# A change to a kernel

A Trainium2 kernel in raw Bass. Each change is traced through the code before it is run; then its result is given, and at the end why.

## The inputs

From the reference program:

~~~python
kernel_name = 'mk_gnn_resnorm_d4_gnn_r8_9eb4a3'
~~~

The reference program's inputs, by name, type and shape:

~~~text
x: float32 [6250, 64]
src: int32 [200000]
dst: int32 [200000]
edge_attr_64: float32 [200000, 64]
edge_weight: float32 [200000]
L0_gnn_W: float32 [4, 64, 64]
L0_gnn_b: float32 [64]
L1_gnn_u: float32 [32, 64]
L1_gnn_W1: float32 [256, 64]
L1_gnn_b1: float32 [64]
L1_gnn_W2: float32 [192, 64]
L1_gnn_b2: float32 [64]
L2_gnn_gamma: float32 [1]
L3_gnn_W: float32 [64, 64]
L3_gnn_b: float32 [64]
L3_gnn_gamma: float32 [64]
L3_gnn_beta: float32 [64]
L3_gnn_alpha: float32 [64]
~~~

## The kernel

This version passes the check below. Parts that the changes do not touch are left out, as marked.

~~~python
import concourse.bass as bass
from concourse import mybir
from contextlib import ExitStack
NODES, D, EDGES = 6250, 64, 200000
P = 128
CHUNKS = 8
SLAB = CHUNKS * P
RING = 4
SLABS = -(-EDGES // (SLAB * RING)) * RING
TURNS = SLABS // RING
COLS = SLABS * CHUNKS
NP = 6400
DUMP = NP - P
ALIGN = 32
WINDOWS = DUMP // ALIGN + 1
BLK, SUB = 1280, 320
BLOCKS = NP // BLK
PUB = BLK // 2
TILES = PUB // P
PASSES = ("degree", "plain", "plain", "plain", "mlp", "plain")
HI = -(-NODES // P)
KEYS = 512
DTILES = NP // P
BATCH = 4
GROUPS = -(-NP * HI // (KEYS * BATCH)) * BATCH
SETS = -(-GROUPS // P)
QUAD = 4
KCOLS = COLS + QUAD
FAR = 4096.0
HALF, QUART = HI * P // 2, HI * P // 16
EPS_LN, EPS_H = 1e-5, 1e-7
class Steps:
    def __init__(self):
        self.base = 0
    def stage(self, turns, *names):
        base, n = self.base, len(names)
        self.base += turns * n
        return lambda turn, name: turn * n + (base + (names.index(name) + 1 if name else 0))
def gnn_kernel(nc, xT, src, dst, weight, eaT, consts, counts, small, mats, gamma_h, out):
    BF16, F16 = mybir.dt.bfloat16, mybir.dt.float16
    F32, I32 = mybir.dt.float32, mybir.dt.int32
    ALU = mybir.AluOpType
    ACT = mybir.ActivationFunctionType
    AX = mybir.AxisListType.X
    RMAX = bass.bass_isa.ReduceOp.max
    ds = bass.ds
    ctx = ExitStack()
    with ctx:
        def sb(name, shape, dt=F32):
            return ctx.enter_context(nc.sbuf_tensor(name, shape, dt))
        def sem(name):
            return ctx.enter_context(nc.semaphore(name))
        X = sb("X", [D, NP])
        ACC_full = sb("ACC", [P, NP])
        ACC = ACC_full[0:D, :]
        T12 = sb("T12", [P, 2 * NP])
        T1, T2 = T12[0:D, 0:NP], T12[0:D, NP:2 * NP]
        QW = T12[:, 0:WINDOWS * D]
        NORM_full = sb("NORM", [P, NP])
        NORM = NORM_full[0:D, :]
        DINV = sb("DINV", [D, NP])
# ... lines 62 to 68 left out
        WORK = sb("WORK", [P, 8192])
# ... lines 70 to 74 left out
        S = [WORK[0:D, i * BLK:(i + 1) * BLK] for i in range(6)]
# ... lines 76 to 82 left out
        nmx = WORK[:, 5000:5000 + SLABS]
        bi = WORK[:, 5200:5200 + SLABS].bitcast(I32)
        bf = WORK[:, 5400:5400 + SLABS]
        top = WORK[:, 5600:5601]
        topx = WORK[:, 5601:5602]
        topi = WORK[:, 5602:5603].bitcast(I32)
        lists = T12[:, 0:5 * KCOLS].rearrange("p (k c) -> p k c", k=5)
        key, low, wa, wb, wc = (T12[:, i * KCOLS:i * KCOLS + COLS] for i in range(5))
        gbase = T12[:, 7860:7860 + GROUPS]
        iota_h = T12[:, 8480:8480 + KEYS // 2].bitcast(F16)
        hot = T12[:, 8740:8740 + QUAD * KEYS // 2].bitcast(BF16).rearrange("p (s n) -> p s n", s=QUAD)
        planes = T12[:, 9764:9764 + QUAD * 4 * P // 2].bitcast(BF16).rearrange("p (s k n) -> p s k n", s=QUAD, k=4)
        q_key = T12[:, 11600:11600 + QUAD]
        q_low = T12[:, 11604:11604 + 3 * QUAD].rearrange("p (k c) -> p k c", k=3)
        q_wc = T12[:, 11616:11616 + QUAD]
        counts_out = ACC_full[:, 0:BATCH * KEYS].bitcast(BF16).rearrange("p (s n) -> p s n", s=2)
        dense_out = WORK[:, 0:2 * BATCH * KEYS].rearrange("p (s b n) -> p s b n", s=2, b=BATCH)
        ranges_sb = WORK[0:1, 4200:4200 + SETS * P * 4].bitcast(I32)
        kmax, kmin, mA, mB = (ACC_full[:, i * COLS:(i + 1) * COLS] for i in range(4))
        tri, one_sq, colno, farno = (T12[:, 11000:11128], T12[:, 11128:11256], NORM_full[:, 0:COLS], NORM_full[:, COLS:2 * COLS])
        rg = T12[:, 11300:11300 + 8 * 2 * SETS]
        g_lo, g_hi, g_n, g_off, g_first, g_last, g_tot, g_set = (rg[:, i * SETS:(i + 1) * SETS] for i in range(8))
        g_int = T12[:, 11500:11500 + SETS].bitcast(I32)
        rg_i = T12[:, 11400:11400 + 4 * SETS].bitcast(I32).rearrange("p (q k) -> p q k", k=4)
        src_f = NORM_full[:, 2 * COLS:3 * COLS]
        src_t = NORM_full[:, 3 * COLS:4 * COLS].bitcast(I32)
        iota_f = WORK[:, 5700:5700 + KEYS]
        part = WORK[:, 0:COLS // 2].bitcast(BF16)
        aw_sb = T12[:, 0:4 * (HALF // 2)].rearrange("p (s n) -> p s n", s=4)
        lt = WORK[:, 5000:5000 + 2 * D].rearrange("p (s f) -> p s f", s=2)
        cst = sb("cst", [P, 2 * P + 5 * D])
        ident, iota = cst[:, 0:P], cst[:, P:2 * P]
# ... lines 115 to 123 left out
        LA = WORK[0:D, 6 * BLK:6 * BLK + D]
        LT = WORK[0:D, 6 * BLK + D:6 * BLK + 2 * D]
        banks = ctx.enter_context(nc.psum_tensor("banks", [P, 8, 512], F32))
        A4 = banks[0:D, 0:4, 0:SUB]
        B4 = banks[0:D, 4:8, 0:SUB]
        table = nc.dram_tensor("table", [NP, D], F32).ap()
        ranges_dram = nc.dram_tensor("ranges", [SETS * P, 4], I32).ap()
        dense_w = nc.dram_tensor("dense_w", [GROUPS * KEYS, P], F32).ap()
        dense_c = nc.dram_tensor("dense_c", [P, GROUPS * KEYS], BF16).ap()
        qtable = nc.dram_tensor("qtable", [NP, D], F32).ap()
# ... lines 134 to 147 left out
        ea_loaded = [sem(f"ea_loaded{u}") for u in range(2)]
        turned_ready = sem("turned_ready")
        ohT_ready = sem("ohT_ready")
        z_ready = sem("z_ready")
        zsum_ready = sem("zsum_ready")
        h_ready = sem("h_ready")
        range_step = sem("range_step")
        ranges_stored, ranges_loaded = sem("ranges_stored"), sem("ranges_loaded")
        quad_taken = sem("quad_taken")
        wc_begun, wc_taken = sem("wc_begun"), sem("wc_taken")
        low_ready = [sem(f"low_ready{v}") for v in range(QUAD)]
        third_ready = [sem(f"third_ready{v}") for v in range(QUAD)]
        pair_ready = [sem(f"pair_ready{v}") for v in range(QUAD)]
        pair_free = [sem(f"pair_free{v}") for v in range(QUAD)]
        group_copied = sem("group_copied")
        batch_stored = sem("batch_stored")
        batches_free = sem("batches_free")
        tile_loaded = [sem(f"tile_loaded{u}") for u in range(4)]
        rows_taken = sem("rows_taken")
        tile_used = sem("tile_used")
        sweep_done = sem("sweep_done")
# ... lines 169 to 172 left out
        published = sem("published")
        q_loaded = sem("q_loaded")
        steps = Steps()
        at_setup = Steps().stage(1, "float", "pad", "negated", "slab_max", "all_max", "base_int", "base",
                                 "base_row", "base_float", "rel", "top", "all_top", "top_int", "round_count", "padded")
        at_range = Steps().stage(1, "low_i", "low", "hi_i", "hi", "key", "far", "neg", "part_a", "wa", "rest_a", "part_b", "wc",
                                 "wb", "kmax", "kmin", "positive", "last", "farno", "gbase", "iota",
                                 *[f"{n}{q}" for q in range(SETS) for n in ("below", "meets", "number", "hi", "distance", "lo")],
                                 "lo_pos", "lo_min", "one", "hi_one", "n", "n_up", "n_int", "n_quads", "quads", "before", "total", "tot", "set0",
                                 *[f"set{q}" for q in range(1, SETS)], "off_a", "first", "end", "four", "delta",
                                 "int0", "int1", "int2")
        at_deg = steps.stage(BLOCKS, "deg1", "deg0", "root0", "root1", "norm", "dinv")
        at_cheb = [steps.stage(1, "scaled", "done") for _ in range(3)]
        LN = ("mean", "centred", "squared", "var", "std", "inverse", "out")
        at_ln0 = steps.stage(BLOCKS, "product", "sum", *LN)
        at_c = steps.stage(1, "c1", "c1b", "c2", "c2b")
        at_P = steps.stage(2 * BLOCKS, "product")
        at_Q = steps.stage(2 * BLOCKS, "product")
        at_ln1 = steps.stage(BLOCKS, "product", "relu", "sum", *LN)
        at_m = []
        for _ in range(2):
# ... lines 194 to 209 left out
        def barrier(eng, n):
            eng.drain().then_inc(stage_done, 1)
            eng.wait_ge(stage_done, 5 * n)
        def begin(eng, at, i):
            if at(i, None):
                eng.wait_ge(node_step, at(i, None))
        def blk(t, i):
            return t[:, ds(i * BLK, BLK)]
        def sub(t, i, j):
            return t[:, ds(i * BLK + j * SUB, SUB)]
        def four(t):
            return t.rearrange("p (j n) -> p j n", j=4)
        def blk4(t, i):
            return four(blk(t, i))
        def quads_of(eng, g, n):
            bounds = ((0, GROUPS * COLS), (1, GROUPS * COLS), (-QUAD * GROUPS * COLS, COLS))
            return [eng.value_load(ranges_sb[0:1, ds(g * 4 + k, 1)], min_val=bounds[k][0], max_val=bounds[k][1]) for k in range(n)]
        def column_of(eng, q, delta):
            return nc.s_assert_within(eng.snap(q * QUAD + delta), 0, COLS - 1, skip_runtime_bounds_check_because="the ranges were made so")
        def slab_no(p, R, r, i, u):
            return (r + R * p) * SLABS + i * RING + u
        block = ctx.enter_context(nc.Block())
        @block.sync
        def _(sp):
            for to, of in ((dst_i, dst), (src_sb[:], src), (w_in, weight), (cst[:], consts), (X[:], xT),
                           (sm[:], small), (mat[:], mats), (gam[:], gamma_h), (colno, counts[:, 0:COLS]),
                           (tri, counts[:, COLS:COLS + P]), (one_sq, counts[:, COLS + P:COLS + 2 * P]),
                           (g_first, counts[:, COLS + 2 * P:COLS + 2 * P + SETS]), (iota_f, counts[:, COLS + 2 * P + SETS:])):
                sp.dma_start(to, of).then_inc(loaded, 16)
            count = [0, 0]
            def end():
                count[0] += 1
                barrier(sp, count[0])
            def publish(k, where):
                sp.wait_ge(rows_ready, 2 * BLOCKS * (k + 1))
                if where is None:
                    pass
                elif where is out:
                    full = NODES // P
                    sp.dma_start(out[0:full * P, :].rearrange("(t p) f -> p t f", p=P), rows[:, 0:full, :]).then_inc(published, 16)
                    sp.dma_start(out[full * P:NODES, :], rows[0:NODES - full * P, full, :]).then_inc(published, 16)
                    count[1] += 32
                else:
                    sp.dma_start(where.rearrange("(t p) f -> p t f", p=P), rows).then_inc(published, 16)
                    count[1] += 16
                if where is not None:
                    sp.wait_ge(published, count[1])
                end()
            sp.wait_ge(range_step, at_range(0, "int2"))
            sp.dma_start(ranges_dram.rearrange("(q p) k -> p q k", p=P), rg_i).then_inc(ranges_stored, 16)
            sp.wait_ge(ranges_stored, 16)
            sp.dma_start(ranges_sb, ranges_dram.rearrange("(a g) k -> a (g k)", a=1)).then_inc(ranges_loaded, 16)
            sp.wait_ge(ranges_loaded, 16)
            end()
            with sp.Fori(0, GROUPS // (2 * BATCH)) as i:
                for u in range(2):
                    sp.wait_ge(group_copied, i * (2 * BATCH) + (u + 1) * BATCH + 2)
                    sp.dma_start(dense_w[ds(i * (2 * BATCH * KEYS) + u * BATCH * KEYS, BATCH * KEYS), :]
                                 .rearrange("(b m j) l -> m b (j l)", b=BATCH, m=P), dense_out[:, u, :, :]).then_inc(batch_stored, 16)
                    sp.dma_start(dense_c[:, ds((i * 2 + u) * (BATCH * KEYS), BATCH * KEYS)], counts_out[:, u, :]).then_inc(batch_stored, 16)
                    sp.wait_ge(batch_stored, i * 64 + (u + 1) * 32)
                    sp.sem_inc(batches_free, 1)
            end()
            R = sp.value_load(rounds_i[0:1, 0:1], min_val=1, max_val=P)
# ... lines 274 to 284 left out
            windows = bass.AP(tensor=row.tensor, offset=row.offset, ap=[[D, P], [ALIGN * D, WINDOWS], [1, D]])
            sp.dma_start(QW.rearrange("p (j f) -> p j f", f=D), windows).then_inc(q_loaded, 16)
            sp.wait_ge(q_loaded, 16)
            end()
            with sp.Fori(0, R) as r:
                with sp.Fori(0, TURNS) as i:
                    for u in range(RING):
                        sp.wait_ge(slabs_free, slab_no(4, R, r, i, u) + 1 + (RING - 2))
                        sp.dma_start(ea_sb[:, u % 2, :], eaT[ds(i * RING + u, 1), :, :].rearrange("a f e -> f (a e)"))\
                          .then_inc(ea_loaded[u % 2], 16)
            end()
            end()
            for l in range(2):
                publish(5 + l, None)
                for sw in range(2):
                    with sp.Fori(0, DTILES // 2) as i:
                        for u in range(4):
                            sp.wait_ge(tile_used, i * 4 + ((2 * l + sw) * 2 * DTILES + u + 1))
                            sp.dma_start(aw_sb[:, u, :], dense_w[0:NP * HI, :].rearrange("(d h) l -> d (h l)", h=HI)[
                                ds(i * (2 * P) + u // 2 * P, P), sw * HALF + u % 2 * (HALF // 2):sw * HALF + (u % 2 + 1) * (HALF // 2)])\
# ... lines 305 to 316 left out
        def _(pool):
            count = [0]
            def end():
                count[0] += 1
                barrier(pool, count[0])
            pool.wait_ge(edges_step, at_setup(0, "slab_max"))
            nc.gpsimd.partition_all_reduce(nmx, nm, P, RMAX).then_inc(edges_step, 1)
            pool.wait_ge(edges_step, at_setup(0, "top"))
            nc.gpsimd.partition_all_reduce(topx, top, P, RMAX).then_inc(edges_step, 1)
            pool.wait_ge(range_step, at_range(0, "wb"))
            nc.gpsimd.partition_all_reduce(kmax, key, P, RMAX).then_inc(range_step, 1)
            nc.gpsimd.partition_all_reduce(kmin, neg, P, RMAX).then_inc(range_step, 1)
            pool.sem_inc(slabs_free, RING)
            pool.sem_inc(transposed, 2)
            for v in range(QUAD):
                pool.sem_inc(pair_free[v], 1)
            pool.sem_inc(pair_ready[QUAD - 1], 1)
            pool.sem_inc(third_ready[QUAD - 1], 1)
            pool.sem_inc(group_copied, 2)
            pool.sem_inc(batches_free, 2)
            pool.sem_inc(tile_used, 4)
            end()
            end()
            R = pool.value_load(rounds_i[0:1, 0:1], min_val=1, max_val=P)
            def gathers(p):
                with pool.Fori(0, R) as r:
                    with pool.Fori(0, TURNS) as i:
                        for u in range(RING):
                            pool.wait_ge(slabs_free, slab_no(p, R, r, i, u) + 1)
                            nc.gpsimd.tensor_copy(idx[:, u, :], src_sb[:, ds((i * RING + u) * CHUNKS, CHUNKS)]).then_inc(idx_ready, 1)
                            pool.wait_ge(idx_ready, slab_no(p - 1, R, r, i, u) + 1)
                            pool.sem_inc(slabs_begun, 1)
                            for c in range(CHUNKS):
                                nc.gpsimd.indirect_dma_start(
                                    out=g_sb[:, u, c * D:(c + 1) * D], out_offset=None, in_=table,
                                    in_offset=bass.IndirectOffsetOnAxis(ap=idx[:, u, c:c + 1], axis=0)).then_inc(gathered[u], 16)
# ... lines 353 to 381 left out
        def _(dve):
            V = nc.vector
            count = [0]
            def end():
                count[0] += 1
                barrier(dve, count[0])
            def did(ins):
                ins.then_inc(node_step, 1)
# ... lines 390 to 421 left out
            def ranges():
                at = lambda name: dve.wait_ge(range_step, at_range(0, name))
                fin = lambda ins: ins.then_inc(range_step, 1)
                fin(V.tensor_scalar(src_t, src_sb[:], P - 1, None, ALU.bitwise_and))
# ... lines 426 to 481 left out
                at("n")
                fin(V.tensor_scalar(g_n, g_n, float(QUAD - 1), None, ALU.add))
                at("n_up")
                fin(V.tensor_copy(g_int, g_n))
                at("n_int")
                fin(V.tensor_scalar(g_int, g_int, QUAD.bit_length() - 1, None, ALU.arith_shift_right))
                at("n_quads")
                fin(V.tensor_copy(g_n, g_int))
                at("total")
                fin(V.tensor_copy(g_tot, banks[:, 1, 0:SETS]))
                fin(V.memset(g_set, 0.0))
                for q in range(1, SETS):
                    at(f"set{q - 1}")
                    fin(V.tensor_tensor(g_set[:, q:q + 1], g_set[:, q - 1:q], g_tot[:, q - 1:q], ALU.add))
                at(f"set{SETS - 1}")
                fin(V.tensor_copy(g_off, banks[:, 0, 0:SETS]))
                at("off_a")
                fin(V.tensor_tensor(g_off, g_off, g_set, ALU.add))
                at("first")
                fin(V.tensor_tensor(g_tot, g_off, g_n, ALU.add))
                fin(V.tensor_scalar(g_hi, g_off, -float(QUAD), None, ALU.mult))
                at("four")
                fin(V.tensor_tensor(g_lo, g_lo, g_hi, ALU.add))
                at("delta")
                for k, v in enumerate((g_off, g_tot, g_lo)):
                    fin(V.tensor_copy(rg_i[:, :, k], v))
            def build_dense():
                with dve.Fori(0, GROUPS) as g:
                    first, past, delta = quads_of(dve, g, 3)
                    with dve.Fori(first, past) as q:
                        now = dve.snap(q + 1, min_val=1, max_val=GROUPS * COLS)
                        col = column_of(dve, q, delta)
                        dve.wait_ge(pair_ready[QUAD - 1], now)
                        V.tensor_copy(q_low, lists[:, 1:4, ds(col, QUAD)])
                        V.tensor_scalar(q_key, lists[:, 0, ds(col, QUAD)], gbase[:, ds(g, 1)], None, ALU.subtract).then_inc(quad_taken, 1)
                        dve.wait_ge(quad_taken, now)
                        for v in range(QUAD):
                            dve.wait_ge(pair_free[v], now)
                            V.tensor_scalar(planes[:, v, 0, :], iota_h[:, 0:P], q_low[:, 0, v:v + 1], None, ALU.is_equal).then_inc(low_ready[v], 1)
                            V.tensor_scalar(hot[:, v, :], iota_h, q_key[:, v:v + 1], None, ALU.is_equal)
                            dve.wait_ge(low_ready[v], now)
                            V.tensor_scalar(planes[:, v, 1, :], planes[:, v, 0, :], q_low[:, 1, v:v + 1], None, ALU.mult)
                            V.tensor_scalar(planes[:, v, 2, :], planes[:, v, 0, :], q_low[:, 2, v:v + 1], None, ALU.mult).then_inc(pair_ready[v], 1)
                end()
            def dense_pass(l):
                V.memset(ACC[:, 2 * HALF:NP], 0.0)
                for sw in range(2):
                    dve.wait_ge(tile_used, 4 + (2 * l + sw + 1) * 2 * DTILES)
                    V.tensor_copy(ACC[:, sw * HALF:(sw + 1) * HALF].rearrange("p (j n) -> p j n", j=8), banks[0:D, :, 0:QUART]).then_inc(sweep_copied, 1)
                end()
            def edge_pass(p, R):
                kind = PASSES[p]
# ... lines 534 to 536 left out
                dve.wait_ge(acc_cleared, p + 1)
                def one_hots(first, slot):
                    for c in range(CHUNKS):
                        last = V.tensor_scalar(oh[:, slot, c, :], iota, roff[:], rel[:, ds(first + c, 1)], ALU.add, ALU.is_equal)
                    last.then_inc(oh_ready, 1)
                with dve.Fori(0, R) as r:
                    dve.wait_ge(round_set, (R + 1) * (2 * p) + r * 2 + 2)
                    one_hots(0, 0)
                    with dve.Fori(0, TURNS) as i:
                        for u in range(RING):
# ... lines 547 to 554 left out
                            dve.wait_ge(slabs_free, n + RING)
                            V.tensor_tensor(ACC[:, ds(pos, P)], ACC[:, ds(pos, P)], banks[0:D, u % 2, 0:P], ALU.add).then_inc(slabs_free, 1)
                    dve.wait_ge(oh_ready, (r + R * p + 1) * (SLABS + 1))
                    V.tensor_scalar(roff[:], roff[:], float(P), None, ALU.add).then_inc(round_set, 1)
                    V.tensor_scalar(pos_i[:], pos_i[:], float(P), float(DUMP), ALU.add, ALU.min).then_inc(round_set, 1)
                end()
            def publish(k, make):
                for i in range(BLOCKS):
                    for u in range(2):
                        dve.wait_ge(transposed, i * 2 + (2 * BLOCKS * k + u + 1))
                        make(i, u, stage[:, u, :], ds(i * BLK + u * PUB, PUB)).then_inc(staged, 1)
                end()
            def scaled(a, b):
                return lambda i, u, to, cols: V.tensor_tensor(to, a[:, cols], b[:, cols], ALU.mult)
            def plain(a):
                return lambda i, u, to, cols: V.tensor_copy(to, a[:, cols])
            def product(at, bias):
                def make(i, u, to, cols):
                    dve.wait_ge(node_step, at(i * 2 + u, "product"))
                    of = banks[0:D, 2 * u:2 * u + 2, 0:SUB]
                    to = to.rearrange("p (j n) -> p j n", j=2)
                    return V.tensor_copy(to, of) if bias is None else V.tensor_scalar(to, of, bias, None, ALU.add)
                return make
            def layer_norm(at, first):
                for i in range(BLOCKS):
                    w = lambda name: dve.wait_ge(node_step, at(i, name))
                    first(i, w)
                    w("mean")
                    did(V.tensor_tensor(blk4(ACC, i), blk4(ACC, i), A4, ALU.subtract))
                    w("std")
                    did(V.reciprocal(S[1], S[1]))
                    w("inverse")
                    did(V.tensor_tensor(blk(X, i), blk(ACC, i), S[1], ALU.mult))
                end()
# ... lines 589 to 592 left out
            R = dve.value_load(rounds_i[0:1, 0:1], min_val=1, max_val=P)
# ... lines 594 to 611 left out
            def first0(i, w):
                w("product")
                did(V.scalar_tensor_tensor(blk4(ACC, i), A4, b0, blk4(X, i), ALU.add, ALU.add))
# ... lines 615 to 624 left out
            def first1(i, w):
                w("relu")
                did(V.tensor_tensor(blk(ACC, i), S[2], blk(X, i), ALU.add))
# ... lines 628 to 771 left out
        def _(act):
            C = nc.scalar
            count = [0]
            def end():
                count[0] += 1
                barrier(act, count[0])
            def did(ins):
                ins.then_inc(node_step, 1)
            def publish(k):
                for i in range(BLOCKS):
                    for u in range(2):
                        act.wait_ge(transposed, i * 2 + (2 * BLOCKS * k + u + 1 + 2))
                        C.activation(rows[:, ds(i * 2 * TILES + u * TILES, TILES), :],
                                     banks[:, 6 + u, 0:TILES * D].rearrange("p (t f) -> p t f", f=D), ACT.Copy).then_inc(rows_ready, 1)
                end()
            def layer_norm(at, first=None):
                for i in range(BLOCKS):
                    w = lambda name: act.wait_ge(node_step, at(i, name))
                    if first:
                        first(i, w)
                    w("centred")
                    did(C.activation(S[0], blk(ACC, i), ACT.Square))
                    w("var")
                    did(C.activation(four(S[1]), B4, ACT.Sqrt, bias=eps_c))
                end()
            end()
            def thirds(g):
                first, past, delta = quads_of(act, g, 3)
                with act.Fori(first, past) as q:
                    now = act.snap(q + 1, min_val=1, max_val=GROUPS * COLS)
                    col = column_of(act, q, delta)
                    act.wait_ge(third_ready[QUAD - 1], now)
                    act.sem_inc(wc_begun, 1)
                    C.activation(q_wc, lists[:, 4, ds(col, QUAD)], ACT.Copy).then_inc(wc_taken, 1)
                    act.wait_ge(wc_taken, now)
                    for v in range(QUAD):
                        act.wait_ge(low_ready[v], now)
                        C.activation(planes[:, v, 3, :], planes[:, v, 0, :], ACT.Copy, scale=q_wc[:, v:v + 1]).then_inc(third_ready[v], 1)
            def groups(i, ends):
                for u in range(2 * BATCH):
                    g = i * (2 * BATCH) + u
                    if not (ends and u == 2 * BATCH - 1):
                        thirds(g + 1)
                    b = u % BATCH
                    _, ended = quads_of(act, g, 2)
                    if b == 0:
                        act.wait_ge(batches_free, i * 2 + (u // BATCH + 1))
                    act.wait_ge(pair_free[QUAD - 1], ended + 1)
                    C.activation(dense_out[:, u // BATCH, b, :], banks[:, u % 2, :], ACT.Copy)
                    C.activation(counts_out[:, u // BATCH, b * KEYS:(b + 1) * KEYS], banks[:, 2 + u % 2, :], ACT.Copy).then_inc(group_copied, 1)
            thirds(0)
            with act.Fori(0, GROUPS // (2 * BATCH) - 1) as i:
                groups(i, False)
            groups(GROUPS // (2 * BATCH) - 1, True)
            end()
            R = act.value_load(rounds_i[0:1, 0:1], min_val=1, max_val=P)
            end()
            for i in range(BLOCKS):
                act.wait_ge(node_step, at_deg(i, "deg0"))
                did(C.activation(S[0], S[0], ACT.Sqrt))
                did(C.activation(S[1], S[1], ACT.Sqrt))
            end()
            for k in range(3):
# ... lines 835 to 842 left out
            with act.Fori(0, R) as r:
                with act.Fori(0, TURNS) as i:
                    for u in range(RING):
                        n = r * SLABS + i * RING + u
                        act.wait_ge(turned_ready, n + 1)
                        C.activation(ohT[:, 0:512], banks[:, 4, :], ACT.Copy)
                        C.activation(ohT[:, 512:1024], banks[:, 5, :], ACT.Copy).then_inc(ohT_ready, 1)
                        act.wait_ge(zsum_ready, n + 1)
                        C.activation(h_sb[:, u % 2, :], h_sb[:, u % 2, :], ACT.Relu).then_inc(h_ready, 1)
            end()
            def first1(i, w):
                w("product")
                did(C.activation(four(S[2]), A4, ACT.Relu, bias=c2))
            layer_norm(at_ln1, first1)
            for l in range(2):
                publish(5 + l)
                for sw in range(2):
                    with act.Fori(0, DTILES // 2) as i:
                        for v in range(2):
                            act.wait_ge(tile_used, i * 4 + ((2 * l + sw) * 2 * DTILES + 2 * v + 2))
                            C.activation(lt[:, v, :], rows[:, ds(i * 2 + v, 1), :], ACT.Copy).then_inc(rows_taken, 1)
                end()
                a1, a2, a3, a4, a5 = at_m[l]
# ... lines 866 to 922 left out
        def _(pe):
            T = nc.tensor
            count = [0]
            def end():
                count[0] += 1
                barrier(pe, count[0])
            def did(ins):
                ins.then_inc(node_step, 1)
            def edge_pass(p, R):
                kind = PASSES[p]
                with pe.Fori(0, R) as r:
                    with pe.Fori(0, TURNS) as i:
                        for u in range(RING):
# ... lines 936 to 938 left out
                            if kind == "mlp":
                                for c in range(CHUNKS):
                                    last = T.transpose(banks[:, 4 + c // 4, c % 4 * P:(c % 4 + 1) * P], oh[:, u % 2, c, :], ident)
                                last.then_inc(turned_ready, 1)
                                pos = pe.value_load(pos_i[0:1, ds(i * RING + u, 1)], min_val=0, max_val=DUMP)
                                pe.wait_ge(ohT_ready, m + 1)
                                pe.wait_ge(ea_loaded[u % 2], (r * (SLABS // 2) + i * (RING // 2) + (u // 2 + 1)) * 16)
                                for c in range(CHUNKS):
                                    z = banks[:, 2 + u % 2, c * D:(c + 1) * D]
                                    T.matmul(z, ohT[:, c * P:(c + 1) * P], QW[:, ds(pos * (D // ALIGN), D)], start=True, stop=False)
                                    last = T.matmul(z, ea_sb[:, u % 2, c * P:(c + 1) * P], W1c, start=False, stop=True)
                                last.then_inc(z_ready, 1)
                                pe.wait_ge(h_ready, m + 1)
                            elif kind == "plain":
                                pe.wait_ge(gathered[u], (((p - 1) * R + r) * TURNS + i + 1) * (16 * CHUNKS))
                            pe.wait_ge(slabs_free, n + 1 + (RING - 2))
                            for c in range(CHUNKS):
                                of = (ones128[:] if kind == "degree" else
                                      (g_sb[:, u, c * D:(c + 1) * D] if kind == "plain" else h_sb[:, u % 2, c * D:(c + 1) * D]))
                                last = T.matmul(banks[0:D, u % 2, 0:P], of, oh[:, u % 2, c, :], start=c == 0, stop=c == CHUNKS - 1)
                            last.then_inc(windows_ready, 1)
                end()
            def build_dense():
                def quad(q, u, begins):
                    now = pe.snap(q + 1, min_val=1, max_val=GROUPS * COLS)
                    for v in range(QUAD):
                        last_v = v == QUAD - 1
                        keys = hot[:, v, :].rearrange("p (m j) -> p j m", j=KEYS // P)
                        pe.wait_ge(pair_ready[v], now + 1 if last_v else now)
                        T.matmul(banks[:, 2 + u, :], planes[:, v, 0, :], hot[:, v, :], start=begins and v == 0, stop=False, skip_group_check=True)
                        pe.wait_ge(third_ready[v], now + 1 if last_v else now)
                        for j in range(KEYS // P):
                            for k in range(3):
                                last = T.matmul(banks[:, u, j * P:(j + 1) * P], keys[:, j, :], planes[:, v, 1 + k, :],
                                                start=begins and v == 0 and j == 0 and k == 0, stop=False, skip_group_check=True)
                        last.then_inc(pair_free[v], 1)
                with pe.Fori(0, GROUPS // 2) as i:
                    for u in range(2):
                        first, past = quads_of(pe, i * 2 + u, 2)
                        pe.wait_ge(group_copied, i * 2 + (u + 1))
                        quad(first, u, True)
                        with pe.If(past > first + 1):
                            with pe.Fori(first + 1, past) as q:
                                quad(q, u, False)
                end()
            def dense_pass(l):
                def tiles(sw, i, first):
                    for u in range(4):
                        if u % 2 == 0:
                            pe.wait_ge(rows_taken, i * 2 + ((2 * l + sw) * DTILES + u // 2 + 1))
                        pe.wait_ge(tile_loaded[u], i * 16 + ((2 * l + sw) * (DTILES // 2) + 1) * 16)
                        for j in range(4):
                            last = T.matmul(banks[0:D, u % 2 * 4 + j, 0:QUART], lt[:, u // 2, :], aw_sb[:, u, j * QUART:(j + 1) * QUART],
                                            start=first and u < 2, stop=False, skip_group_check=True)
                        last.then_inc(tile_used, 1)
                for sw in range(2):
                    if l or sw:
                        pe.wait_ge(sweep_copied, 2 * l + sw)
                    tiles(sw, 0, True)
                    with pe.Fori(1, DTILES // 2) as i:
                        tiles(sw, i, False)
                end()
            def publish(k, before=None):
                for i in range(BLOCKS):
                    for u in range(2):
# ... lines 1004 to 1009 left out
                        for t in range(TILES):
                            last = T.transpose(banks[:, 6 + u, t * D:(t + 1) * D], stage[:, u, t * P:(t + 1) * P], ident[0:D, 0:D])
                        last.then_inc(transposed, 1)
                end()
            def product(at, W):
                def before(i, u):
                    for j in range(2):
                        last = T.matmul(banks[0:D, 2 * u + j, 0:SUB], W, X[:, ds(i * BLK + u * PUB + j * SUB, SUB)], start=True, stop=True)
                    did(last)
                return before
            def times(to, W, of, start=True, stop=True):
                for j in range(4):
                    last = T.matmul(to[:, j, :], W, of(j), start=start, stop=stop)
                return last
            def many(to, i, pairs):
                for j in range(4):
                    for k, (W, a) in enumerate(pairs):
                        last = T.matmul(to[:, j, :], W, sub(a, i, j), start=k == 0, stop=k == len(pairs) - 1)
                return last
            def s_of(k):
                return lambda j: S[k][:, j * SUB:(j + 1) * SUB]
            def layer_norm(at, pairs=None):
                for i in range(BLOCKS):
                    w = lambda name: pe.wait_ge(node_step, at(i, name))
                    if pairs:
                        begin(pe, at, i)
                        did(many(A4, i, pairs))
                    w("sum")
                    did(times(A4, MEAN, lambda j: sub(ACC, i, j)))
                    w("squared")
                    did(times(B4, MEAN, s_of(0)))
                end()
            pe.wait_ge(range_step, at_range(0, "quads"))
            T.matmul(banks[:, 0, 0:SETS], tri, g_n, start=True, stop=True).then_inc(range_step, 1)
            T.matmul(banks[:, 1, 0:SETS], one_sq, g_n, start=True, stop=True).then_inc(range_step, 1)
            end()
            build_dense()
            R = pe.value_load(rounds_i[0:1, 0:1], min_val=1, max_val=P)
# ... lines 1048 to 1103 left out
def kernel(**inputs):
# ... lines 1105 to 1109 left out
    def columns(v, fill):
        padded = np.full(SLABS * SLAB, fill, v.dtype)
        padded[:EDGES] = v
        return np.ascontiguousarray(padded.reshape(COLS, P).T)
# ... lines 1114 to 1148 left out
    aps = {k: nc.dram_tensor("in_" + k, v.shape, mybir.dt.from_np(v.dtype), kind="ExternalInput").ap() for k, v in arrays.items()}
    out = nc.dram_tensor("out", (NODES, D), mybir.dt.float32, kind="ExternalOutput").ap()
# ... lines 1151 to 1154 left out
~~~

## The check

Each version is built for the chip and then run in the instruction-level simulator with its race detector on. The run must end, and the outputs must be finite and agree with the reference within bounds. A version can fail by a data race, a semaphore race, a deadlock, NaN or inf, wrong values, a read of memory that it has not written, or a refusal by the build. The simulator fills memory that was never written with NaN and refuses most reads of bytes that still belong to an earlier tile.

## Change 1, to the kernel above

~~~diff
--- before.py
+++ after.py
@@ -25,6 +25,8 @@
 GROUPS = -(-NP * HI // (KEYS * BATCH)) * BATCH
 SETS = -(-GROUPS // P)
 QUAD = 4
+QRING = 4
+SPAN = 8
 KCOLS = COLS + QUAD
 FAR = 4096.0
 HALF, QUART = HI * P // 2, HI * P // 16
@@ -92,9 +94,7 @@
         iota_h = T12[:, 8480:8480 + KEYS // 2].bitcast(F16)
         hot = T12[:, 8740:8740 + QUAD * KEYS // 2].bitcast(BF16).rearrange("p (s n) -> p s n", s=QUAD)
         planes = T12[:, 9764:9764 + QUAD * 4 * P // 2].bitcast(BF16).rearrange("p (s k n) -> p s k n", s=QUAD, k=4)
-        q_key = T12[:, 11600:11600 + QUAD]
-        q_low = T12[:, 11604:11604 + 3 * QUAD].rearrange("p (k c) -> p k c", k=3)
-        q_wc = T12[:, 11616:11616 + QUAD]
+        quads = T12[:, 11600:11600 + QRING * 5 * QUAD].rearrange("p (s k c) -> p s k c", s=QRING, k=5)
         counts_out = ACC_full[:, 0:BATCH * KEYS].bitcast(BF16).rearrange("p (s n) -> p s n", s=2)
         dense_out = WORK[:, 0:2 * BATCH * KEYS].rearrange("p (s b n) -> p s b n", s=2, b=BATCH)
         ranges_sb = WORK[0:1, 4200:4200 + SETS * P * 4].bitcast(I32)
@@ -102,6 +102,7 @@
         tri, one_sq, colno, farno = (T12[:, 11000:11128], T12[:, 11128:11256], NORM_full[:, 0:COLS], NORM_full[:, COLS:2 * COLS])
         rg = T12[:, 11300:11300 + 8 * 2 * SETS]
         g_lo, g_hi, g_n, g_off, g_first, g_last, g_tot, g_set = (rg[:, i * SETS:(i + 1) * SETS] for i in range(8))
+        g_all, g_allint = T12[:, 11510:11511], T12[:, 11511:11512].bitcast(I32)
         g_int = T12[:, 11500:11500 + SETS].bitcast(I32)
         rg_i = T12[:, 11400:11400 + 4 * SETS].bitcast(I32).rearrange("p (q k) -> p q k", k=4)
         src_f = NORM_full[:, 2 * COLS:3 * COLS]
@@ -154,9 +155,9 @@
         range_step = sem("range_step")
         ranges_stored, ranges_loaded = sem("ranges_stored"), sem("ranges_loaded")
         quad_taken = sem("quad_taken")
-        wc_begun, wc_taken = sem("wc_begun"), sem("wc_taken")
+        quads_begun = sem("quads_begun")
+        quad_used = sem("quad_used")
         low_ready = [sem(f"low_ready{v}") for v in range(QUAD)]
-        third_ready = [sem(f"third_ready{v}") for v in range(QUAD)]
         pair_ready = [sem(f"pair_ready{v}") for v in range(QUAD)]
         pair_free = [sem(f"pair_free{v}") for v in range(QUAD)]
         group_copied = sem("group_copied")
@@ -179,8 +180,8 @@
                                  "wb", "kmax", "kmin", "positive", "last", "farno", "gbase", "iota",
                                  *[f"{n}{q}" for q in range(SETS) for n in ("below", "meets", "number", "hi", "distance", "lo")],
                                  "lo_pos", "lo_min", "one", "hi_one", "n", "n_up", "n_int", "n_quads", "quads", "before", "total", "tot", "set0",
-                                 *[f"set{q}" for q in range(1, SETS)], "off_a", "first", "end", "four", "delta",
-                                 "int0", "int1", "int2")
+                                 *[f"set{q}" for q in range(1, SETS)], "all", "off_a", "first", "end", "four", "delta", "turns",
+                                 "int0", "int1", "int2", "turns_up", "turns_int", "turns_set")
         at_deg = steps.stage(BLOCKS, "deg1", "deg0", "root0", "root1", "norm", "dinv")
         at_cheb = [steps.stage(1, "scaled", "done") for _ in range(3)]
         LN = ("mean", "centred", "squared", "var", "std", "inverse", "out")
@@ -255,7 +256,7 @@
                 if where is not None:
                     sp.wait_ge(published, count[1])
                 end()
-            sp.wait_ge(range_step, at_range(0, "int2"))
+            sp.wait_ge(range_step, at_range(0, "turns_set"))
             sp.dma_start(ranges_dram.rearrange("(q p) k -> p q k", p=P), rg_i).then_inc(ranges_stored, 16)
             sp.wait_ge(ranges_stored, 16)
             sp.dma_start(ranges_sb, ranges_dram.rearrange("(a g) k -> a (g k)", a=1)).then_inc(ranges_loaded, 16)
@@ -330,12 +331,25 @@
             pool.sem_inc(transposed, 2)
             for v in range(QUAD):
                 pool.sem_inc(pair_free[v], 1)
-            pool.sem_inc(pair_ready[QUAD - 1], 1)
-            pool.sem_inc(third_ready[QUAD - 1], 1)
+            pool.sem_inc(quad_used, QRING)
             pool.sem_inc(group_copied, 2)
             pool.sem_inc(batches_free, 2)
             pool.sem_inc(tile_used, 4)
             end()
+            def take(q, g, col):
+                slot = q & (QRING - 1)
+                pool.wait_ge(quad_used, q + 1)
+                pool.sem_inc(quads_begun, 1)
+                nc.gpsimd.tensor_copy(quads[:, ds(slot, 1), 1:5, :].rearrange("p s k c -> p (s k) c"), lists[:, 1:5, ds(col, QUAD)])
+                nc.gpsimd.tensor_tensor(quads[:, ds(slot, 1), 0, :].rearrange("p s c -> p (s c)"), lists[:, 0, ds(col, QUAD)],
+                                        gbase[:, ds(g, 1)].to_broadcast([P, QUAD]), ALU.subtract).then_inc(quad_taken, 1)
+            with pool.Fori(0, GROUPS) as g:
+                first, past, delta = quads_of(pool, g, 3)
+                with pool.Fori(first, past) as q:
+                    take(q, g, column_of(pool, q, delta))
+            _, past = quads_of(pool, GROUPS - 1, 2)
+            for k in range(QRING - 1):
+                take(pool.snap(past + k, min_val=0, max_val=GROUPS * COLS), 0, 0)
             end()
             R = pool.value_load(rounds_i[0:1, 0:1], min_val=1, max_val=P)
             def gathers(p):
@@ -494,6 +508,7 @@
                     at(f"set{q - 1}")
                     fin(V.tensor_tensor(g_set[:, q:q + 1], g_set[:, q - 1:q], g_tot[:, q - 1:q], ALU.add))
                 at(f"set{SETS - 1}")
+                fin(V.tensor_tensor(g_all, g_set[:, SETS - 1:SETS], g_tot[:, SETS - 1:SETS], ALU.add))
                 fin(V.tensor_copy(g_off, banks[:, 0, 0:SETS]))
                 at("off_a")
                 fin(V.tensor_tensor(g_off, g_off, g_set, ALU.add))
@@ -503,25 +518,32 @@
                 at("four")
                 fin(V.tensor_tensor(g_lo, g_lo, g_hi, ALU.add))
                 at("delta")
+                fin(V.tensor_scalar(g_all, g_all, float(QRING - 1 - (SETS * P - GROUPS)), None, ALU.add))
                 for k, v in enumerate((g_off, g_tot, g_lo)):
                     fin(V.tensor_copy(rg_i[:, :, k], v))
+                at("turns")
+                fin(V.tensor_copy(g_allint, g_all))
+                at("turns_up")
+                fin(V.tensor_scalar(g_allint, g_allint, QRING.bit_length() - 1, None, ALU.arith_shift_right))
+                at("turns_int")
+                fin(V.tensor_copy(rg_i[0:1, 0, 3:4], g_allint[0:1, :]))
             def build_dense():
-                with dve.Fori(0, GROUPS) as g:
-                    first, past, delta = quads_of(dve, g, 3)
-                    with dve.Fori(first, past) as q:
-                        now = dve.snap(q + 1, min_val=1, max_val=GROUPS * COLS)
-                        col = column_of(dve, q, delta)
-                        dve.wait_ge(pair_ready[QUAD - 1], now)
-                        V.tensor_copy(q_low, lists[:, 1:4, ds(col, QUAD)])
-                        V.tensor_scalar(q_key, lists[:, 0, ds(col, QUAD)], gbase[:, ds(g, 1)], None, ALU.subtract).then_inc(quad_taken, 1)
+                turns = dve.value_load(ranges_sb[0:1, 3:4], min_val=GROUPS // QRING, max_val=GROUPS * COLS // QRING)
+                with dve.Fori(0, turns) as i:
+                    for s in range(QRING):
+                        now = dve.snap(i * QRING + (s + 1), min_val=1, max_val=GROUPS * COLS)
                         dve.wait_ge(quad_taken, now)
                         for v in range(QUAD):
+                            q_key, q_low, *q_w = (quads[:, s, k, v:v + 1] for k in range(5))
                             dve.wait_ge(pair_free[v], now)
-                            V.tensor_scalar(planes[:, v, 0, :], iota_h[:, 0:P], q_low[:, 0, v:v + 1], None, ALU.is_equal).then_inc(low_ready[v], 1)
-                            V.tensor_scalar(hot[:, v, :], iota_h, q_key[:, v:v + 1], None, ALU.is_equal)
+                            V.tensor_scalar(planes[:, v, 0, :], iota_h[:, 0:P], q_low, None, ALU.is_equal).then_inc(low_ready[v], 1)
+                            last = V.tensor_scalar(hot[:, v, :], iota_h, q_key, None, ALU.is_equal)
                             dve.wait_ge(low_ready[v], now)
-                            V.tensor_scalar(planes[:, v, 1, :], planes[:, v, 0, :], q_low[:, 1, v:v + 1], None, ALU.mult)
-                            V.tensor_scalar(planes[:, v, 2, :], planes[:, v, 0, :], q_low[:, 2, v:v + 1], None, ALU.mult).then_inc(pair_ready[v], 1)
+                            for k in range(3):
+                                last = V.tensor_scalar(planes[:, v, 1 + k, :], planes[:, v, 0, :], q_w[k], None, ALU.mult)
+                            last.then_inc(pair_ready[v], 1)
+                        dve.wait_ge(pair_ready[QUAD - 1], now)
+                        dve.sem_inc(quad_used, 1)
                 end()
             def dense_pass(l):
                 V.memset(ACC[:, 2 * HALF:NP], 0.0)
@@ -795,34 +817,15 @@
                     did(C.activation(four(S[1]), B4, ACT.Sqrt, bias=eps_c))
                 end()
             end()
-            def thirds(g):
-                first, past, delta = quads_of(act, g, 3)
-                with act.Fori(first, past) as q:
-                    now = act.snap(q + 1, min_val=1, max_val=GROUPS * COLS)
-                    col = column_of(act, q, delta)
-                    act.wait_ge(third_ready[QUAD - 1], now)
-                    act.sem_inc(wc_begun, 1)
-                    C.activation(q_wc, lists[:, 4, ds(col, QUAD)], ACT.Copy).then_inc(wc_taken, 1)
-                    act.wait_ge(wc_taken, now)
-                    for v in range(QUAD):
-                        act.wait_ge(low_ready[v], now)
-                        C.activation(planes[:, v, 3, :], planes[:, v, 0, :], ACT.Copy, scale=q_wc[:, v:v + 1]).then_inc(third_ready[v], 1)
-            def groups(i, ends):
+            with act.Fori(0, GROUPS // (2 * BATCH)) as i:
                 for u in range(2 * BATCH):
-                    g = i * (2 * BATCH) + u
-                    if not (ends and u == 2 * BATCH - 1):
-                        thirds(g + 1)
                     b = u % BATCH
-                    _, ended = quads_of(act, g, 2)
+                    _, past = quads_of(act, i * (2 * BATCH) + u, 2)
                     if b == 0:
                         act.wait_ge(batches_free, i * 2 + (u // BATCH + 1))
-                    act.wait_ge(pair_free[QUAD - 1], ended + 1)
+                    act.wait_ge(pair_free[QUAD - 1], past + 1)
                     C.activation(dense_out[:, u // BATCH, b, :], banks[:, u % 2, :], ACT.Copy)
                     C.activation(counts_out[:, u // BATCH, b * KEYS:(b + 1) * KEYS], banks[:, 2 + u % 2, :], ACT.Copy).then_inc(group_copied, 1)
-            thirds(0)
-            with act.Fori(0, GROUPS // (2 * BATCH) - 1) as i:
-                groups(i, False)
-            groups(GROUPS // (2 * BATCH) - 1, True)
             end()
             R = act.value_load(rounds_i[0:1, 0:1], min_val=1, max_val=P)
             end()
@@ -962,24 +965,32 @@
                 def quad(q, u, begins):
                     now = pe.snap(q + 1, min_val=1, max_val=GROUPS * COLS)
                     for v in range(QUAD):
-                        last_v = v == QUAD - 1
                         keys = hot[:, v, :].rearrange("p (m j) -> p j m", j=KEYS // P)
-                        pe.wait_ge(pair_ready[v], now + 1 if last_v else now)
+                        pe.wait_ge(pair_ready[v], now)
                         T.matmul(banks[:, 2 + u, :], planes[:, v, 0, :], hot[:, v, :], start=begins and v == 0, stop=False, skip_group_check=True)
-                        pe.wait_ge(third_ready[v], now + 1 if last_v else now)
                         for j in range(KEYS // P):
                             for k in range(3):
                                 last = T.matmul(banks[:, u, j * P:(j + 1) * P], keys[:, j, :], planes[:, v, 1 + k, :],
                                                 start=begins and v == 0 and j == 0 and k == 0, stop=False, skip_group_check=True)
                         last.then_inc(pair_free[v], 1)
-                with pe.Fori(0, GROUPS // 2) as i:
-                    for u in range(2):
-                        first, past = quads_of(pe, i * 2 + u, 2)
-                        pe.wait_ge(group_copied, i * 2 + (u + 1))
-                        quad(first, u, True)
-                        with pe.If(past > first + 1):
-                            with pe.Fori(first + 1, past) as q:
-                                quad(q, u, False)
+                with pe.Fori(0, GROUPS // SPAN) as i:
+                    first, = quads_of(pe, i * SPAN, 1)
+                    past = quads_of(pe, i * SPAN + (SPAN - 1), 2)[1]
+                    with pe.If(past < first + (SPAN + 1)):
+                        for u in range(SPAN):
+                            pe.wait_ge(group_copied, i * SPAN + (u + 1))
+                            quad(first + u, u % 2, True)
+                    with pe.Else():
+                        with pe.Fori(0, SPAN // 2) as j:
+                            for u in range(2):
+                                first, past = quads_of(pe, i * SPAN + j * 2 + u, 2)
+                                pe.wait_ge(group_copied, i * SPAN + j * 2 + (u + 1))
+                                quad(first, u, True)
+                                with pe.If(past > first + 1):
+                                    with pe.Fori(first + 1, past) as q:
+                                        quad(q, u, False)
+                for v in range(QUAD):
+                    pe.drain().then_inc(pair_free[v], QRING - 1)
                 end()
             def dense_pass(l):
                 def tiles(sw, i, first):
~~~

### Trace

1. The hunks in order.
   - Constants: QRING = 4 and SPAN = 8 are new.
   - `quads` at T12 11600 replaces `q_key`, `q_low` and `q_wc`. `g_all` and `g_allint` sit at 11510 and 11511.
   - Semaphores: `wc_begun`, `wc_taken` and `third_ready` go; `quads_begun` and `quad_used` come.
   - `at_range` gains "all", "turns", "turns_up", "turns_int" and "turns_set". SP waits for "turns_set".
   - Pool: a producer `take` fills the ring; the initial increments change.
   - DVE: `ranges` computes the number of turns; `build_dense` consumes the ring and makes all three weighted planes.
   - ACT: `thirds` goes and the copies stay.
   - PE: spans of 8 groups with If/Else, then a drain that adds 3 to each `pair_free`.

2. Constants and layout. HI = 49 and NP*HI = 313600; 313600/2048 rounds up to 154, so GROUPS = 616 and SETS = 5. SLABS = 196, COLS = 1568, KCOLS = 1572. `lists` ends at 7860, `gbase` at 8476, `hot` at 9764, `planes` at 10788, `tri` and `one_sq` at 11256, `rg` at 11380, `rg_i` at 11420, `g_int` at 11505. `g_all` at 11510 is clear of them, and `quads` takes 11600 to 11680 out of 12800. 616/8 = 77 exactly, so PE spans and ACT trips both cover all groups.

3. Step counts of `range_step`. After `at(f"set{SETS - 1}")` the code issues "all", then "off_a", "first", "end", "four", "delta", "turns", "int0" to "int2", "turns_up", "turns_int", "turns_set". That is the name list's order. Does overwriting `g_tot` at "end" hurt `g_all`? The wait at "off_a" lies past "all", so that read has completed. Each of copy, shift and final copy waits for its predecessor. The store to `rg_i[0:1, 0, 3:4]` touches k = 3 of row 0, which lands at `ranges_sb[0:1, 3:4]`. The SP store waits for "turns_set", the last.

4. Is the turn count right? `g_all` is the sum over 640 group entries, since `one_sq` supplies each set's total and `g_set` the earlier sets. Adding 3 - 24 gives T + 3 when each of the 24 entries past 616 has one quad; shifting by 2 gives ceil(T/4). That each padded entry counts one quad depends on left-out lines of `ranges`, so it is not decided here. The printed "one" and "hi_one" steps and the rounding with `n + 3` then shift fit a minimum of one. The load minimum, 616//4 = 154, fits T >= 616.

5. Pool supply against DVE demand. Pool takes q = 0..T-1 from the ranges and then T, T+1, T+2. DVE consumes 4*ceil(T/4), at most T+3. With T = 617 the turns are 155 and DVE consumes 620 = T+3. With T = 616 it consumes 616 and three entries stay unused. No starvation follows.

6. Ring reuse. Pool does `pool.wait_ge(quad_used, q + 1)` with 4 put in before the barrier. q = 0..3 pass at 4; q = 4 needs 5, so quad 0 is finished; q = 100 needs 101, so 97 quads, 0..96, are finished, and slot 0 last held quad 96. At q = T+2, T-1 quads must be done, which happens without any padded quad. DVE raises `quad_used` by a sequencer operation: could it fire ahead of the reads? `dve.wait_ge(pair_ready[QUAD - 1], now)` precedes it, and that increment is attached to the quad's last engine instruction.

7. Two Pool writes, one increment. `quad_taken` is attached only to the subtraction. The Trainium skill's GPSIMD page says a core starts instruction N+1 once its share of N is finished, and that an instruction completes when all eight cores have drained. Thus the full completion of the subtraction covers the copy. Neither instruction reads bytes the other wrote, so the cross-core stale-read warning is not met.

8. New Pool operands. All are SBUF fp32, none PSUM. The copy is [128,4,4] to [128,4,4]; the subtraction uses [128,4] with a step-0 second input. Does merging the size-one `s` (stride 20) with `k` (4 by stride 4) get refused? `eaT[ds(...,1),:,:].rearrange("a f e -> f (a e)")` already merges such a size-one, non-contiguous dimension. `lists` columns reach 1567+3 = 1570 < 1572, and all five rows were already read there by DVE and ACT. `q & (QRING - 1)` on a register and `to_broadcast` are builder matters that no printed line settles.

9. DVE planes. `q_key, q_low, *q_w` gives rows 0 to 4: key, low, wa, wb, wc. Previously rows 2, 3 and 4 scaled planes 1, 2 and 3; now `planes[:, v, 1 + k, :]` with `q_w[k]` does the same. Plane 0 is read after `low_ready[v]`. The rewrite of `hot` and `planes` waits for `pair_free[v] >= now`: initial 1, so quad n needs n PE quads, meaning the previous reader is done.

10. Removed waits. `third_ready` gated PE on ACT's plane 3; that plane now precedes the `pair_ready` increment on DVE. `pair_ready[3]` lost its initial 1, and PE's `now + 1` became `now`: quad 0 waits for 1, which its own last multiplication supplies. `wc_taken` guarded `q_wc`; `quad_taken` now covers row 4.

11. PE spans. `past < first + 9` means at most 8 quads over 8 groups; with at least one each, exactly one per group, so `quad(first + u, u % 2, True)` is right. Group g waits for `group_copied >= g + 1`; initial 2, so groups through g-2 have been copied, the last user of bank g%2. For span 76, u = 7: 616, hence 614 copied. The Else branch has the same arithmetic with `i * SPAN + j * 2 + u`. ACT waits for `pair_free[3] >= past + 1`, so the bank is complete. PE meanwhile writes only the other parity, leaving no bank shared.

12. The tail. Padded quad T waits for `pair_free >= T+1`, met by PE's last matmul; T+1 and T+2 need T+2 and T+3, supplied by the drain's +3, which makes T+4. Could that increment satisfy an ACT or DVE wait early? It is on a drain, which waits for the engine to go idle, so the matmul increments precede it. An increment of 3 on an instruction is the question: the skill's overview says compute semaphores go by 1, while the printed code adds 2 and 4 by `sem_inc` and only 1 by `then_inc`. No printed line shows a refusal, so this remains a modest risk.

13. Ends and barriers. Pool's new work sits between its first and second `end()`, and ACT and DVE keep their counts. Every engine that reads `ranges_sb` does so after the first barrier. `dense_out` ends at WORK 4096, below `ranges_sb` at 4200. The chain Pool, DVE, PE, ACT, SP has no backward wait that the initial values fail to open.

14. Weighing. No certain fault was found. The riskiest new access is Pool's overwrite of a ring slot, closed by `pool.wait_ge(quad_used, q + 1)` with the `pair_ready` wait before `dve.sem_inc(quad_used, 1)`. Residual risks are the hidden count of padded groups (a hang if wrong) and builder acceptance of `Else`, `&` and the drain's +3. The forecast is a pass.

Verdict before the run: it passes the check (chance of passing: 77 in 100).

### Result

The version passed the check.

## Why change 1 passed

A near version deadlocked:

~~~text
DeadlockException: Deadlock detected!
simulate(): machine quiescent with 17 timeline(s) still parked — deadlock:
  core 0 I-128: parked on SemWait { wait: SyncWait { sync_type: semaphore, id: 103, ant_name: Some("stage_done"), wait_mode: sem_ge_imm, wait_value: Some(10), wait_reg: None }, receive_overhead_ns: 0 }
  core 0 I-2022: parked on SemWait { wait: SyncWait { sync_type: semaphore, id: 138, ant_name: Some("pair_free0"), wait_mode: sem_ge_reg, wait_value: None, wait_reg: Some("DVE_tmp_2018") }, receive_overhead_ns: 7 }
[cut]
~~~

From that version to this one:

~~~diff
--- before.py
+++ after.py
@@ -990,4 +990,6 @@
                                     with pe.Fori(first + 1, past) as q:
                                         quad(q, u, False)
+                for v in range(QUAD):
+                    pe.drain().then_inc(pair_free[v], QRING - 1)
                 end()
             def dense_pass(l):
~~~

DVE consumes quads in turns of QRING = 4, so it runs 4*ceil(T/4) quads for T real ones, up to three more than PE multiplies. Each of these still meets `dve.wait_ge(pair_free[v], now)`.

Without the drains, `pair_free[v]` ends at 1 + T: one from Pool, T from PE's matmuls. The first padded quad needs T+1 and passes. The second needs T+2, which nothing supplies. With `pe.drain().then_inc(pair_free[v], QRING - 1)` the count reaches T+4, and the largest demand, T+3, is met.

The near version differs only in these drains. Its message shows I-2022 parked on `pair_free0` with a wait value in register `DVE_tmp_2018`, which fits DVE's first wait (v = 0) in a padded quad. I-128, parked on `stage_done` for 10, is likely an engine held at the second barrier. The parked position implies at least two padded quads, so T mod 4 was likely 1 or 2; T itself is not printed.

The rule comes from the code: a consumer rounded up to a ring's size needs its waits fed for the padding. The increment stands on a drain after the loops, and the PSUM page says a drain waits for the engine to go idle. The extra counts therefore cannot release an ACT copy before the real matmuls finish.

On a chip. No chip run of this version is shown, and a pass in the simulator leaves that open.

The trace in hindsight. The forecast was right. Step 12 decided it: it found that padded quads T+1 and T+2 need T+2 and T+3 and that the drain gives T+4, exactly the gap the near run shows. Step 5 checked the Pool side, also correctly. The pass settles, for builder and simulator, step 8's doubts about `&` and `to_broadcast`, `pe.Else()`, and step 12's increment of 3 on a drain. Step 4 rested on left-out lines of `ranges` for one quad per padded group entry; the run ended, but the count is still not printed.

To carry over. When a consumer's loop is rounded up to whole turns of a ring, compare its highest wait value on every semaphore with the total increments, including those from engines that do not run the padded trips.
